# A change to a kernel

A Trainium2 kernel in raw Bass. Each change is traced through the code before it is run; then its result is given, and at the end why.

## The inputs

From the reference program:

~~~python
kernel_name = 'mk_flamingo_gated_d4_seqx_r8_4cd68b'
~~~

The reference program's inputs, by name, type and shape:

~~~text
x: float32 [16, 128, 128]
ctx_1024: float32 [16, 128, 128]
mask_1x1xSxS2_ik0: int32 [1, 1, 128, 128]
g_xattn: float32 [4]
g_ffn: float32 [4]
L0_ffn_Wr: float32 [128, 8]
L0_ffn_Wg: float32 [8, 128, 256]
L0_ffn_Wu: float32 [8, 128, 256]
L0_ffn_Wd: float32 [8, 256, 128]
L1_xattn_hW: float32 [128, 128]
L1_xattn_hb: float32 [128]
L1_xattn_cW: float32 [128, 128]
L1_xattn_cb: float32 [128]
L1_xattn_qW: float32 [128, 128]
L1_xattn_qb: float32 [128]
L1_xattn_kW: float32 [128, 128]
L1_xattn_kb: float32 [128]
L1_xattn_vW: float32 [128, 128]
L1_xattn_vb: float32 [128]
L1_xattn_oW: float32 [128, 128]
L1_xattn_ob: float32 [128]
L1_ffn_router_w: float32 [16, 128]
L1_ffn_bias: float32 [16]
L1_ffn_gate_w: float32 [16, 128, 128]
L1_ffn_up_w: float32 [16, 128, 128]
L1_ffn_down_w: float32 [16, 128, 128]
L1_ffn_sh_gate_w: float32 [128, 256]
L1_ffn_sh_up_w: float32 [128, 256]
L1_ffn_sh_down_w: float32 [256, 128]
L2_xattn_Wq: float32 [128, 128]
L2_xattn_bq: float32 [128]
L2_xattn_Wk: float32 [128, 128]
L2_xattn_bk: float32 [128]
L2_xattn_Wv: float32 [128, 128]
L2_xattn_bv: float32 [128]
L2_xattn_Wo: float32 [128, 128]
L2_xattn_bo: float32 [128]
L2_ffn_slot_init: float32 [64, 128]
L2_ffn_slot_scale: float32 [64, 1]
L2_ffn_w1: float32 [64, 256]
L2_ffn_b1: float32 [64]
L2_ffn_w2: float32 [64, 64]
L2_ffn_b2: float32 [64]
L2_ffn_gru_wih: float32 [384, 128]
L2_ffn_gru_whh: float32 [384, 128]
L2_ffn_gru_bih: float32 [384]
L2_ffn_gru_bhh: float32 [384]
L2_ffn_wv: float32 [128, 128]
L2_ffn_bv: float32 [128]
L2_ffn_wo: float32 [128, 128]
L2_ffn_bo: float32 [128]
L2_ffn_tau: float32 [1]
L3_xattn_w_q: float32 [128, 128]
L3_xattn_b_q: float32 [128]
L3_xattn_w_k: float32 [128, 128]
L3_xattn_b_k: float32 [128]
L3_xattn_w_v: float32 [128, 128]
L3_xattn_b_v: float32 [128]
L3_xattn_w_o: float32 [128, 128]
L3_xattn_b_o: float32 [128]
L3_ffn_gate_w: float32 [32, 128]
L3_ffn_gate_bias: float32 [32]
L3_ffn_w_gate: float32 [32, 64, 128]
L3_ffn_w_up: float32 [32, 64, 128]
L3_ffn_w_down: float32 [32, 128, 64]
L3_ffn_sh_gate: float32 [128, 128]
L3_ffn_sh_up: float32 [128, 128]
L3_ffn_sh_down: float32 [128, 128]
~~~

## The kernel

This version passes the check below. Parts that the changes do not touch are left out, as marked.

~~~python
from contextlib import ExitStack
import numpy as np
import concourse.bass as bass
from concourse import mybir
F32 = mybir.dt.float32
BF16 = mybir.dt.bfloat16
I32 = mybir.dt.int32
F32R = mybir.dt.float32r
ALU = mybir.AluOpType
ACT = mybir.ActivationFunctionType
AX = mybir.AxisListType
P = 128
NB = 16
GB = 4
NG = NB // GB
TG = GB * P
# ... lines 17 to 19 left out
TAKEN = 3.0e38
# ... lines 21 to 26 left out
SLOTS = 64
SLOT_HID = 64
SLOT_TOP = 8
MOE = {
    1: dict(E=8, F=256, SH=0, K=2, GK=0),
    3: dict(E=16, F=128, SH=256, K=4, GK=2),
    7: dict(E=32, F=64, SH=128, K=8, GK=4),
}
for _m in MOE.values():
    _m["NR"] = _m["E"] * _m["F"] // P
# ... lines 37 to 46 left out
SMALL = dict(
# ... lines 48 to 55 left out
    slot_init=(SLOTS, P), slot_scale=(SLOTS, 1), w1x=(P, SLOT_HID), w1m=(P, SLOT_HID),
    b1=(SLOT_HID, 1), w2=(SLOT_HID + 1, SLOTS), wih=(P, 3 * P), whh=(P, 3 * P),
# ... lines 58 to 69 left out
FIRST_N = PHASES + MOE[1]["E"]
# ... lines 71 to 84 left out
PLACE = Place()
# ... lines 86 to 88 left out
    def add(self, instruction):
        instruction.then_inc(self.sem, 1)
        self.n += 1
        return self.n
    def settle(self, n=None):
        self.eng.wait_ge(self.sem, self.n if n is None else n)
# ... lines 95 to 99 left out
def build(nc, small_d, const_d, constb_d, x_d, ctx_d, mask_d, moe_d, out_d, wrow_d):
    with ExitStack() as ctx:
        def sb(name, shape, dt=F32):
            return ctx.enter_context(nc.sbuf_tensor(name, shape, dt))
# ... lines 104 to 115 left out
        X = sb("X", [P, NB * P])
# ... lines 117 to 124 left out
        def S(name, a=0, b=None):
# ... lines 126 to 132 left out
        xhat = [sb(f"xhat{i}", [P, TG]) for i in range(2)]
# ... lines 134 to 146 left out
        class Area:
            def __init__(self):
                self.at = 0
            def at_tile(self, i, shape, of=shared):
                self.at = i * TG
                return self.tile(shape, of)
# ... lines 153 to 162 left out
        def token_tile(g, j):
            return X[:, bass.ds(g * TG + j * P, P)]
# ... lines 165 to 168 left out
        def norm_stats(st, g, negate=False):
# ... lines 170 to 175 left out
            if negate:
                nc.vector.tensor_scalar(neg_mean[:], mv[:, :, 0], -1.0, None, ALU.mult)
            nc.vector.tensor_scalar(var[:], mv[:, :, 1], LN_EPS, None, ALU.add).then_inc(sem("var_ready"), 1)
        def norm_apply(dve, g, s, h):
            dve.wait_ge(sem("rstd_ready"), s + 2)
            for j in range(GB):
                ins = nc.vector.tensor_scalar(xhat[h][:, j * P:(j + 1) * P], token_tile(g, j),
                                              mv[:, j, 0:1], rstd[:, j:j + 1], ALU.subtract, ALU.mult)
            ins.then_inc(sem("xhat_ready"), 1)
        def finish_dve(dve, g, s):
            dve.wait_ge(sem("yt_ready"), s)
            nc.vector.tensor_tensor(X[:, bass.ds(g * TG, TG)], X[:, bass.ds(g * TG, TG)], T[:],
# ... lines 188 to 195 left out
        def norm_pe(pe, s, h):
# ... lines 197 to 199 left out
            for j in range(GB):
                ins = nc.tensor.transpose(T[:, j * P:(j + 1) * P], xhat[h][:, j * P:(j + 1) * P], ident)
# ... lines 202 to 216 left out
        def weights_lo(eng, e, p, q, k, done):
            c = piece(p, q)
            eng.wait_ge(sem(f"w_hi{p}"), 2 * q + k + 1)
            e.tensor_tensor(w_lo[k][:, c], w_raw[k][:, c], w_hi[k][:, c].bitcast(F32), ALU.subtract)\
# ... lines 221 to 260 left out
        def p0_dve(dve, st):
# ... lines 262 to 271 left out
            def apply(g):
                dve.wait_ge(sem("p0_rstd"), g + 1)
                for j in range(GB):
                    ins = v.tensor_scalar(xhat0[g][:, j * P:(j + 1) * P], token_tile(g, j),
                                          mv0[:, g, j, 0:1], rstd0[:, g, j:j + 1], ALU.subtract, ALU.mult)
                ins.then_inc(sem("p0_xhat"), 1)
            def mask(g):
                dve.wait_ge(sem("p0_scores"), g + 1)
                v.tensor_tensor(sm[g][:].rearrange("p (j t) -> p j t", j=GB),
                                B[g][:].rearrange("p (j t) -> p j t", j=GB),
                                K("causal").unsqueeze(1).to_broadcast([P, GB, P]), ALU.mult)\
                    .then_inc(sem("p0_masked"), 1)
            def update(g):
                dve.wait_ge(sem("p0_out"), g + 1)
                x = X[:, g * TG:(g + 1) * TG]
                v.scalar_tensor_tensor(x, OUT0[g][:], tgate[:, 0:1], x, ALU.mult, ALU.add)\
# ... lines 288 to 343 left out
        slots = sb("slots", [SLOTS, P])
        mean_w = sb("mean_w", [SLOTS, 1])
        hs_t = sb("hs_t", [P, SLOTS])
        hs_half = sb("hs_half", [P, SLOTS])
        mean_t = sb("mean_t", [P, 1])
        b1x = sb("b1x", [SLOT_HID, 1])
        gh_rz = sb("gh_rz", [P, 2, SLOTS])
        gh_half = sb("gh_half", [P, SLOTS])
# ... lines 352 to 357 left out
        def setup_pe(pe, step):
# ... lines 359 to 364 left out
            elif step == 1:
# ... lines 366 to 370 left out
                nc.tensor.transpose(T[:, SLOTS:2 * SLOTS], slots[:], ident[0:SLOTS, 0:SLOTS])
                ins = mm(T[:, 2 * SLOTS:2 * SLOTS + 1], slots[:], mean_w[:], start=True, stop=True)
            else:
# ... lines 374 to 376 left out
                for c in range(3):
                    mm(T[:, SLOTS * (c + 1):SLOTS * (c + 2)], S("whh", c * P, (c + 1) * P), hs_t[:],
# ... lines 379 to 382 left out
        def setup_dve(dve, st):
# ... lines 384 to 387 left out
            st.add(v.memset(mean_w[:], 1.0 / SLOTS))
            st.settle()
            v.tensor_scalar(slots[:], S("slot_init"), S("slot_scale"), None, ALU.mult).then_inc(sem("setup_slots"), 1)
# ... lines 391 to 400 left out
            st.add(v.tensor_copy(hs_t[:], T[:, SLOTS:2 * SLOTS]))
            st.add(v.tensor_scalar(hs_half[:], T[:, SLOTS:2 * SLOTS], 0.5, None, ALU.mult))
            st.add(v.tensor_copy(mean_t[:], T[:, 2 * SLOTS:2 * SLOTS + 1]))
            st.settle()
            st.add(v.tensor_copy(bias2_in[0][:], bcols[:, 2:3].to_broadcast([P, P])))
            st.add(v.tensor_copy(bias2_in[1][:], S("ob").to_broadcast([P, P])))
# ... lines 407 to 413 left out
            for c in range(2):
                st.add(v.tensor_scalar(gh_rz[:, c, :], T[:, SLOTS * (c + 1):SLOTS * (c + 2)],
                                       brz[:, c:c + 1], None, ALU.add))
            st.add(v.tensor_scalar(gh_half[:], T[:, 3 * SLOTS:4 * SLOTS], S("bhh", 2, 3), 0.5, ALU.add, ALU.mult))
            st.add(v.tensor_scalar(bias2[:], T[:, 2 * P:3 * P], tgate[:, 2:3], None, ALU.mult))
# ... lines 419 to 421 left out
            for p, k in ((4, 3), (5, 4), (6, 5)):
                st.add(v.tensor_tensor(ybias[:, p:p + 1], bcols[:, k:k + 1], tgate[:, p:p + 1], ALU.mult))
            yield
            st.add(v.tensor_scalar(minus_r[:], ident, -1.0, None, ALU.mult))
            st.add(v.tensor_scalar(mtmp[:], mask_i[:], 0, None, ALU.is_equal))
            st.settle()
            st.add(v.tensor_scalar(maskb[:], mtmp[:].unsqueeze(1).to_broadcast([P, GB, P]), MASKED, None, ALU.mult))
            yield
            st.add(v.tensor_scalar(rtau[:], S("tau"), -1.0, None, ALU.mult))
# ... lines 431 to 435 left out
            st.add(v.reciprocal(rtau[:], rtau[:]))
# ... lines 437 to 440 left out
            st.settle()
            st.add(v.memset(vh[0][:, :, DK], 1.0))
            for k in range(2):
                st.add(v.memset(vc[0][k * HALF:(k + 1) * HALF, :, k * VW + DK], 1.0))
            st.settle()
            v.engine_nop().then_inc(sem("setup_done"), 1)
        SETUP_DVE = (2, 4, 6, 12, 14, 16, 17, 18, 19, 20)
        SETUP_PE = (4, 6, 12)
        area1 = Area()
        sg = [area1.tile([P, TG]) for i in range(ACTIVE)]
        bcs = [sb(f"bcs{i}", [P, TG])[:] for i in range(BROADCAST)]
        hid = [area1.tile([P, TG]) for i in range(HIDDEN)]
        x_hi0, x_hi0_r = two_views("x_hi0", [P, TG])
        x_lo0, x_lo0_r = two_views("x_lo0", [P, TG])
        x_hi = [x_hi0_r[:], area1.tile([P, TG], shared_r)]
        x_lo = [x_lo0_r[:], area1.tile([P, TG], shared_r)]
        k2, q2, v2, pr2, pn2, pt2, aq2, xr, xr_t = (area1.tile([P, TG]) for _ in range(9))
        mx2, nb2, rs2, ri2, var2, rstd2, neg_mean2, offset2 = (
            sb(n, [P, GB]) for n in ("mx2", "nb2", "rs2", "ri2", "var2", "rstd2", "neg_mean2", "offset2"))
        mv2 = sb("mv2", [P, GB, 2])
        R = B[5]
        SCALE2 = float(P) ** -0.5
        w_row = sb("w_row", [32, TG])
        route = {}
        for p, m in MOE.items():
            E, NGR = m["E"], m["E"] // m["EG"]
# ... lines 467 to 473 stand in the diff
                t.update(r1=sb(f"r1_{p}", [P, GB, E]))
            if m["GK"]:
                t.update(
# ... lines 477 to 490 stand in the diff
            yield
            for j in range(GB):
                st.add(nc.vector.match_replace(out=work[:, j, :], in_to_replace=rep[:, j, :],
                                               in_values=vals[:, j, :], imm_value=TAKEN))
            st.settle()
        def per_expert(a, E):
            return a.unsqueeze(2).to_broadcast([P, GB, E])
        def normed(dve, st, t, E, factor, eps):
# ... lines 499 to 506 stand in the diff
            v.scalar_tensor_tensor(t["comb"][:], t["w"][:], factor, per_expert(t["rec"][:], E),
                                   ALU.mult, ALU.mult).then_inc(sem("comb_ready"), 1)
        def logits_of(p):
            return T[:, 0:GB * MOE[p]["E"]].rearrange("p (j e) -> p j e", j=GB)
        def route_top2(dve, st, p, g):
            m, t, v = MOE[p], route[p], nc.vector
            E, k = m["E"], PLACE.no[p] + g
            dve.wait_ge(sem("logits"), k + 1)
            v.tensor_copy(t["vals"][:, :, 0:E], logits_of(p)).then_inc(sem("logits_read"), 1)
            dve.wait_ge(sem("logits_read"), k + 1)
            yield
# ... lines 518 to 528 stand in the diff
            m, t, v = MOE[p], route[p], nc.vector
            E, NGR = m["E"], m["E"] // m["EG"]
            dve.wait_ge(sem("logits_read"), PLACE.no[p] + g + 1)
            if (p, g) == (7, 0):
                st.add(v.tensor_scalar(t["sig"][:], t["sig"][:], 1.0, None, ALU.add))
                st.settle()
                st.add(v.reciprocal(t["sig"][:], t["sig"][:]))
                st.settle()
            st.add(v.tensor_tensor(t["s"][:].rearrange("p (j n) e -> p j (n e)", j=GB), t["sig"][:],
                                   S(f"rb{p}").unsqueeze(1).to_broadcast([P, GB, E]), ALU.add))
            st.settle()
            at = 0
            for d in (1, 2, 3):
                st.add(v.tensor_tensor(t["pair"][:, :, at:at + 4 - d], t["s"][:, :, 0:4 - d],
                                       t["s"][:, :, d:4], ALU.add))
                at += 4 - d
            st.settle()
            st.add(v.tensor_reduce(t["gv"][:, :, 0:NGR], t["pair"][:].rearrange("p (j n) e -> p j n e", j=GB),
                                   AX.X, ALU.max))
            st.settle()
            yield
            yield from top_k(st, t["gv"], t["m8"], t["grep"], t["gwork"], m["GK"])
# ... lines 551 to 574 stand in the diff
            return (route_groups if MOE[p]["GK"] else route_top2)(dve, st, p, g)
        class Stream:
            def __init__(self, phases, ride):
                self.groups = [(p, g) for p in phases for g in range(NG)]
                self.first, self.chunks, self.at, self.ride = [], [], {}, {}
                for G, (p, g) in enumerate(self.groups):
                    self.first.append(len(self.chunks))
                    self.chunks += [(G, i) for i in range(MOE[p]["NC"])]
                self.n0 = PLACE.n0[phases[0]]
                end = len(self.groups) - 1
                for G, (p, g) in enumerate(self.groups):
                    NC = MOE[p]["NC"]
                    to = self.groups[G + 1][0] if G < end else None
                    if G == end:
                        table = dict(xt=1, query=3, key=6, value=9, result=LAG + 3) if ride else dict(result=LAG + 2)
                    else:
                        table = dict(xt=1, logits=4, result=LAG + 3, turn=NC - 2 if MOE[to]["GK"] else NC - 3)
                    if (p, g) == (7, 0):
                        table.update(xt=1, logits=6)
                    if (p, g) == (1, 0):
                        table = dict(xt=8, logits=10, turn=NC)
                    for what, i in table.items():
                        self.at[what, self.first[G] + i] = G
                    if G < end:
                        self.at["stats", self.first[G] + NC - 7] = G
                if ride:
                    for g in range(NG):
# ... lines 602 to 685 left out
        def ride_dve(dve, st, g, what):
            v = nc.vector
            def js(a):
                return a.rearrange("p (j k) -> p j k", j=GB)
            if what == "stats":
# ... lines 691 to 696 left out
                v.tensor_scalar(neg_mean2[:], mv2[:, :, 0], -1.0, None, ALU.mult)
# ... lines 698 to 701 left out
            elif what == "max":
                dve.wait_ge(sem("ride_score"), g + 1)
                st.add(v.tensor_reduce(mx2[:], js(R[:]), AX.X, ALU.max))
                st.settle()
                v.tensor_scalar(nb2[:], mx2[:], -SCALE2, None, ALU.mult).then_inc(sem("ride_nb"), 1)
            elif what == "norm":
                dve.wait_ge(sem("ride_exp"), g + 1)
                st.add(v.reciprocal(ri2[:], rs2[:]))
                st.settle()
                v.tensor_tensor(js(pn2), js(pr2), ri2[:].unsqueeze(2).to_broadcast([P, GB, P]), ALU.mult)\
# ... lines 712 to 715 left out
            else:
                dve.wait_ge(sem("ride_out"), g + 1)
                dve.wait_ge(sem("ride_biased"), g + 1)
                x = X[:, g * TG:(g + 1) * TG]
                v.scalar_tensor_tensor(x, R[:], tgate[:, 2:3], x, ALU.mult, ALU.add).then_inc(sem("ride_updated"), 1)
                dve.wait_ge(sem("ride_updated"), g + 1)
        def ride_pool(pool, g, what):
            gp = nc.gpsimd
            if what == "power":
# ... lines 725 to 727 left out
                gp.tensor_tensor(offset2[:], neg_mean2[:], rstd2[:], ALU.mult).then_inc(sem("ride_offset"), 1)
            else:
                pool.wait_ge(sem("ride_xhat"), g + 1)
                x = X[:, g * TG:(g + 1) * TG].rearrange("p (j d) -> p j d", j=GB)
                gp.tensor_tensor(x, x, bias2[:].unsqueeze(1).to_broadcast([P, GB, P]), ALU.add)\
# ... lines 733 to 748 left out
        def turn_pe(pe, p):
            pe.wait_ge(sem("comb_ready"), PLACE.no[p] + 1)
            for j in range(GB):
                ins = nc.tensor.transpose(T[0:MOE[p]["E"], j * P:(j + 1) * P], route[p]["comb"][:, j, :], ident)
# ... lines 753 to 756 left out
        def scores_act(act, p, g=0):
            if MOE[p]["GK"]:
                act.wait_ge(sem("logits"), PLACE.no[p] + g + 1)
                nc.scalar.activation(route[p]["sig"][:], logits_of(p), ACT.Sigmoid)\
                    .then_inc(sem("logits_read"), 1)
            else:
                act.wait_ge(sem("shifted"), PLACE.no[p] + g + 1)
                nc.scalar.activation(route[p]["sig"][:], route[p]["r1"][:], ACT.Exp)\
                    .then_inc(sem("exp_ready"), 1)
        def turned_act(act, p, g=0):
# ... lines 767 to 770 left out
            nc.scalar.copy(w_row[0:MOE[p]["E"], :], T[0:MOE[p]["E"], :]).then_inc(sem("w_row_ready"), 1)
        def x_low_dve(dve, p):
            dve.wait_ge(sem("x_hi_ready"), PLACE.no[p] + 1)
            nc.vector.tensor_tensor(x_lo[0], xhat_t[0][:], x_hi[0].bitcast(F32), ALU.subtract)\
# ... lines 775 to 796 left out
        def stream_pe(pe, run):
# ... lines 798 to 810 left out
            def turn(p, g):
                pe.wait_ge(sem("comb_ready"), PLACE.no[p] + g + 1)
                for j in range(GB):
                    ins = nc.tensor.transpose(T[0:MOE[p]["E"], j * P:(j + 1) * P], route[p]["comb"][:, j, :], ident)
                ins.then_inc(sem("turned"), 1)
            def normed(s):
                pe.wait_ge(sem("xhat_ready"), s + 1)
                for j in range(GB):
                    ins = nc.tensor.transpose(T[:, j * P:(j + 1) * P], xhat[s % 2][:, j * P:(j + 1) * P], ident)
# ... lines 820 to 907 left out
        def stream_act(act, run):
            n0 = run.n0
            def apply(s, js):
                act.wait_ge(sem("offset_ready"), s)
                for j in js:
                    ins = nc.scalar.activation(xhat[s % 2][:, j * P:(j + 1) * P], token_tile(s % NG, j), ACT.Identity,
                                               bias=offset[:, j:j + 1], scale=rstd[:, j:j + 1])
                if GB - 1 in js:
# ... lines 916 to 972 left out
        def moe_sp(sp, p, g, between=None):
            m, k0 = MOE[p], PLACE.no[p]
            NR, E, PER = m["NR"], m["E"], m["PER"]
            sp.wait_ge(sem("w_row_ready"), k0 + g + 1)
            sp.dma_start(wrow_d[k0 + g, 0:E, :], w_row[0:E, :]).then_inc(sem("w_stored"), 16)
# ... lines 978 to 1013 left out
        def stream_pool(pool, run):
            n0 = run.n0
            gp = nc.gpsimd
            def power(s):
                pool.wait_ge(sem("var_ready"), s + 1)
                gp.tensor_tensor(rstd[:], var[:], minus_half[:], ALU.pow).then_inc(sem("rstd_ready"), 1)
                if run is STREAMS[0]:
                    pool.wait_ge(sem("rstd_ready"), s + 2)
                    gp.tensor_tensor(offset[:], neg_mean[:], rstd[:], ALU.mult).then_inc(sem("offset_ready"), 1)
            def apply(s, js):
# ... lines 1024 to 1026 left out
                for j in js:
                    ins = gp.tensor_scalar(xhat[s % 2][:, j * P:(j + 1) * P], token_tile(s % NG, j),
                                           mv[:, j, 0:1], rstd[:, j:j + 1], ALU.subtract, ALU.mult)
                if GB - 1 in js:
# ... lines 1031 to 1033 left out
            for n, (G, i) in enumerate(run.chunks):
                p, g = run.groups[G]
                m = MOE[p]
                if i >= m["SHARED"]:
# ... lines 1038 to 1041 left out
                    gp.tensor_tensor(hid[(n0 + n) % HIDDEN], hid[(n0 + n) % HIDDEN],
                                     bcs[(PLACE.k0[p] + r // m["PER"]) % BROADCAST], ALU.mult)\
# ... lines 1044 to 1057 left out
        def stream_dve(dve, st, run):
# ... lines 1059 to 1066 left out
            for n, (G, i) in enumerate(run.chunks):
# ... lines 1068 to 1076 left out
                nc.vector.tensor_tensor(hid[(n0 + n) % HIDDEN], sg[(n0 + n) % ACTIVE], up[:], ALU.mult)\
# ... lines 1078 to 1092 left out
                if H is not None and H + 1 < len(run.groups):
                    h = run.step(H + 1) % 2
                    dve.wait_ge(sem("x_hi_ready"), PLACE.no[run.groups[0][0]] + H + 2)
                    nc.vector.tensor_tensor(x_lo[h], T[:], x_hi[h].bitcast(F32), ALU.subtract)\
# ... lines 1097 to 1112 left out
        area4 = Area()
        SC, PT, PV = B[0:2], B[2], B[4:6]
        qh = [area4.at_tile(25 + i, [P, TG], shared_r) for i in range(HEAD_TILES)]
        kh = [area4.at_tile(23 + i, [P, TG], shared_r) for i in range(2)]
        k_each = [area4.at_tile(i, [P, HEAD_TILES, TG], shared_r) for i in (15, 9)]
        comp_hi = {"k": area4.at_tile(19, [P, TG], shared_r), "q": area4.at_tile(21, [P, TG], shared_r)}
        comp_lo = {"k": area4.at_tile(20, [P, TG], shared_r), "q": area4.at_tile(22, [P, TG], shared_r)}
        es = [area4.at_tile(13 + i, [P, TG]) for i in range(2)]
        pt = [area4.at_tile(i, [P, TG]) for i in range(2)]
        os = area4.at_tile(2, [P, TG])
        osb = area4.at_tile(5, [P, GB, HEADS, DK])
        oT = area4.at_tile(6, [P, TG])
        oc = area4.at_tile(7, [P, 2, HEADS // 2, DK])
# ... lines 1126 to 1162 left out
        def compact_dve(dve, p, g, kq):
            _, e, _, _ = runs(p)
            dve.wait_ge(sem(f"compact_hi_{kq}"), e + g + 1)
            nc.vector.scalar_tensor_tensor(comp_lo[kq][:], T[:], S(f"b{kq}{p}"), comp_hi[kq].bitcast(F32),
                                           ALU.add, ALU.subtract).then_inc(sem(f"compact_lo_{kq}"), 1)
# ... lines 1168 to 1220 left out
        def divided_dve(dve, st, p, q):
# ... lines 1222 to 1226 left out
            st.add(v.reciprocal(rden[:, 0:n], back[:, :, DK]))
            st.settle()
            dst = oc[:, :, 4 * (a - 2):4 * (a - 1), :] if coarse(p, a) else osb[:, :, 4 * a:4 * a + 4, :]
            v.tensor_tensor(dst, back[:, :, 0:DK].rearrange("p (x i) d -> p x i d", i=HEAD_TILES),
                            rden[:, 0:n].rearrange("p (x i) -> p x i", i=HEAD_TILES).unsqueeze(3)
                            .to_broadcast([P, n // 4, 4, DK]), ALU.mult).then_inc(sem("heads_osb_ready"), 1)
# ... lines 1233 to 1242 left out
                                  T[:, 0:2 * P].rearrange("p (y x n) -> p y x n", y=2, x=2))\
                .then_inc(sem("up_ready"), 1)
        def heads_turned_pe(pe, p, g):
            _, e, eq, _ = runs(p)
            pe.wait_ge(sem("heads_osb_ready"), eq + QUADS * (g + 1))
            for j in range(GB):
                ins = nc.tensor.transpose(T[:, j * P:(j + 1) * P],
                                          osb[:, j, :, :].rearrange("p n d -> p (n d)"), ident)
            ins.then_inc(sem("heads_oT_mm"), 1)
        def heads_turned_act(act, p, g):
            _, e, _, _ = runs(p)
            act.wait_ge(sem("heads_oT_mm"), e + g + 1)
            nc.scalar.copy(oT[:], T[:]).then_inc(sem("heads_oT_ready"), 1)
        def output_pe(pe, p, g):
            _, e, _, _ = runs(p)
            pe.wait_ge(sem("heads_oT_ready"), e + g + 1)
            nc.tensor.matmul(Y[:], S(f"Wo{p}"), oT[:], start=True, stop=True).then_inc(sem("y_ready"), 1)
        def group(c):
            return 4 + 2 * (c // NG), c % NG
        CYCLES = 2 * NG
        ALL = CYCLES * NU
        S4 = STEP[4]
        FIRST = dict(rows=4, key=8, query=10, result=12, value=14)
        LATER = dict(rows=10, key=8, query=11, result=13, value=4)
        SLOT_STEPS = dict(
            mm=((1, "sv", 3), (2, "xt", 2), (2, "y", 3), (3, "hid", 2), (4, "yt", 3), (5, "logit", 2), (10, "in", 2),
# ... lines 1269 to 1275 stand in the diff
            at = 0
            for c in range(2, 3 + NG):
                for t, what, d in steps:
                    if 0 <= c - d < NG:
                        at += 1
                        SLOT_COUNT[e, what, c - d] = at
        def slots_done(e, what, f):
            return sem(f"slots_{e}"), SLOT_COUNT[e, what, f]
        FINAL = dict(rows=1, key=8, query=11, result=15, value=4)
        ROUTE = dict(low=2, logits=3, exp=4, first=5, turn=12, row=13)
        def steps_of(c):
            return FIRST if c == 0 else LATER if c + 1 < CYCLES else FINAL
        def heads_pe(pe):
            mm = nc.tensor.matmul
            pe.wait_ge(sem("constb_loaded"), 16)
            def score(u):
                c, t = divmod(u, NU)
                p, g = group(c)
                a, j = divmod(t, GB)
                w, q = width(p, a), u // GB
                if j == 0:
                    pe.wait_ge(sem("heads_k_each"), q + 1)
                    pe.wait_ge(sem(f"heads_q{a}"), 16 * COPIES * (c + 1))
                if u >= 2:
                    pe.wait_ge(sem("heads_es_ready"), u - 1)
                else:
# ... lines 1302 to 1308 left out
            def shift(u):
                w = unit_width(u)
                pe.wait_ge(sem("max_ready"), u + 1)
                mm(SC[u % 2][0:w, 0:4 * w].rearrange("p (i k) -> p i k", i=HEAD_TILES), minus_r[0:w, 0:w],
                   mxh[u % 2][0:w, :].unsqueeze(2).to_broadcast([w, HEAD_TILES, w]),
# ... lines 1314 to 1344 left out
            def rows(c):
# ... lines 1346 to 1352 left out
                for j in range(GB):
                    ins = nc.tensor.transpose(T[:, tiles(j)], xhat[(c + 1) % 2][:, tiles(j)], ident)
# ... lines 1355 to 1364 left out
            for n in range(ALL + 3):
# ... lines 1366 to 1368 left out
                if 0 <= n - 1 < ALL:
                    shift(n - 1)
                if c < CYCLES:
# ... lines 1372 to 1376 left out
                    if t == 6 and c > NG:
                        if c < 3 + NG:
                            pe.wait_ge(*slots_done("dve", "x", c - 3))
# ... lines 1380 to 1382 left out
                    if t == 7 and c > 0:
                        if c > NG:
                            pe.wait_ge(sem("up_ready"), c - NG)
                        elif c >= 3:
                            pe.wait_ge(*slots_done("dve", "x", c - 3))
# ... lines 1388 to 1408 left out
                    if t == at["value"] and c + 1 < CYCLES:
                        if c == 0:
                            pe.wait_ge(sem("x_updated"), S4)
                        elif 3 <= c < 3 + NG:
                            pe.wait_ge(*slots_done("act", "ysb", c - 3))
# ... lines 1414 to 1426 left out
                for q in (n // GB - 2, n // GB - 3):
                    if 0 <= q < ALL // GB and back_at(q) == n:
                        if q % QUADS == 2 and 3 <= c <= 2 + NG:
                            pe.wait_ge(*slots_done("act", "at", c - 3))
# ... lines 1431 to 1435 left out
        def heads_act(act):
            for n in range(ALL + 3):
                c, t = divmod(n, NU)
                if c < CYCLES:
# ... lines 1440 to 1448 left out
                    if t == ROUTE["exp"] and c + 1 == CYCLES:
                        act.wait_ge(sem("logits"), PLACE.no[7] + 1)
                        nc.scalar.activation(route[7]["sig"][:], logits_of(7), ACT.Exp, scale=-1.0)\
# ... lines 1452 to 1527 left out
        def one_head_pool(pool, p, g, a, heads=range(HEAD_TILES)):
# ... lines 1529 to 1534 left out
            for i in heads:
                ins = nc.gpsimd.tensor_tensor(k_each[a % 2][:, i, cols], kh[a % 2][:, cols].bitcast(F32),
                                              K("rowmask")[:, i:i + 1].to_broadcast([P, TG * width(p, a) // P]),
                                              ALU.mult)
            if HEAD_TILES - 1 in heads:
                ins.then_inc(sem("heads_k_each"), 1)
        def heads_pool(pool):
            def power(s):
                pool.wait_ge(sem("var_ready"), s + 1)
                nc.gpsimd.tensor_tensor(rstd[:], var[:], minus_half[:], ALU.pow).then_inc(sem("rstd_ready"), 1)
            def power5(f):
                pool.wait_ge(sem("var5_ready"), f + 1)
                nc.gpsimd.tensor_tensor(rstd5[:], var5[:], minus_half[:], ALU.pow).then_inc(sem("rstd5_ready"), 1)
            after_down(pool, 3, NG - 1, HID_EARLY)
            one_head_pool(pool, 4, 0, 1, (0,))
            power(S4 + 1)
            one_head_pool(pool, 4, 0, 1, (1, 2, 3))
            for c in range(CYCLES):
                one_head_pool(pool, *group(c), 2)
                if c and c + 1 < CYCLES:
                    power(S4 + c + 1)
                one_head_pool(pool, *group(c), 3)
                if c >= NG:
                    weights_both(pool, 7, c - NG)
                if c + 1 < CYCLES:
                    one_head_pool(pool, *group(c + 1), 0)
                if c + 2 == CYCLES:
# ... lines 1562 to 1567 stand in the diff
            v = nc.vector
            def apply(s):
                dve.wait_ge(sem("rstd_ready"), s + 2)
                for j in range(GB):
                    ins = v.tensor_scalar(xhat[s % 2][:, tiles(j)], token_tile(s % NG, j),
                                          mv[:, j, 0:1], rstd[:, j:j + 1], ALU.subtract, ALU.mult)
                ins.then_inc(sem("xhat_ready"), 1)
            def divide(n):
                for q in (n // GB - 2, n // GB - 3):
                    if 0 <= q < ALL // GB and back_at(q) + 1 == n:
                        divided_dve(dve, st, group(q // QUADS)[0], q % (QUADS * NG))
            pieces = route_dve(dve, st, 7)
            for n in range(ALL):
                c, t = divmod(n, NU)
                at = steps_of(c)
                if t == 0:
                    st.restart()
                w = unit_width(n)
                dve.wait_ge(sem("heads_score_mm"), n + 1)
                v.tensor_reduce(mxh[n % 2][0:w, :], SC[n % 2][0:w, 0:4 * w].rearrange("p (i k) -> p i k", i=4),
                                AX.X, ALU.max).then_inc(sem("max_ready"), 1)
                if n == 0:
                    norm_stats(st, 1)
                if n == 2:
                    apply(S4 + 1)
                if t == 0 and c == 1:
                    v.memset(h5[SLOT_HID:SLOT_HID + 1, :], 1.0).then_inc(sem("ones_ready5"), 1)
# ... lines 1595 to 1598 left out
                if t == at["query"] + 1 and c + 1 < CYCLES:
                    compact_dve(dve, *group(c + 1), "q")
                if t == at["result"]:
                    finish_dve(dve, (c + NG - 1) % NG, S4 + c)
                if t == at["value"] and c + 1 < CYCLES:
                    values_dve(dve, *group(c + 1))
                slots_dve(dve, st, c, t)
                divide(n)
                if t == 5 and 0 < c < CYCLES - 1:
                    norm_stats(st, (c + 1) % NG)
                if t == 9 and 0 < c < CYCLES - 1:
                    apply(S4 + c + 1)
                if t == 10 and c + 2 == CYCLES:
                    norm_stats(st, 0)
                if t == 14 and c + 2 == CYCLES:
                    apply(S4 + CYCLES)
                if t == ROUTE["low"] and c + 1 == CYCLES:
                    x_low_dve(dve, 7)
                if t >= ROUTE["first"] and c + 1 == CYCLES:
                    next(pieces, None)
                if t == 14 and c + 1 == CYCLES:
                    norm_stats(st, 1)
            divide(ALL + 1)
        NS = GB * SLOTS
        def bank5(i, rows=P, cols=TG):
            return bcs[i][0:rows, 0:cols]
# ... lines 1625 to 1632 stand in the diff
        m85 = sb("m85", [P, GB, 8])
        tot5, rec5, var5, rstd5 = (sb(n, [P, GB]) for n in ("tot5", "rec5", "var5", "rstd5"))
        mv5 = sb("mv5", [P, GB, 2])
# ... lines 1636 to 1641 stand in the diff
                ins = nc.tensor.transpose(T[:, tiles(j)], ysb5[:, tiles(j)], ident)
            ins.then_inc(sem("slots_mm"), 1)
        def riding(c):
            return c - 2 if 2 <= c < 2 + NG else None
        def leaving(c):
            return c - 3 if 3 <= c < 3 + NG else None
        def slots_pe(pe, c, t):
            mm, f, old = nc.tensor.matmul, riding(c), leaving(c)
            if t == 1 and old is not None:
                pe.wait_ge(*slots_done("dve", "hn", old))
                for j in range(GB):
                    ins = mm(Z[0:SLOTS, tiles(j)], hn5[:, j * SLOTS:(j + 1) * SLOTS], wvo[:], start=True, stop=True)
                ins.then_inc(sem("slots_mm"), 1)
            if t == 2 and f is not None:
                if f:
                    pe.wait_ge(*slots_done("act", "sv", f - 1))
                pe.wait_ge(*slots_done("dve", "xhat", f))
                for j in range(GB):
                    ins = nc.tensor.transpose(Z[:, tiles(j)], xhat5[:, tiles(j)], ident)
                ins.then_inc(sem("slots_mm"), 1)
            if t == 2 and old is not None:
                pe.wait_ge(*slots_done("act", "sv", old))
                pe.wait_ge(*slots_done("act", "at", old))
                pe.wait_ge(sem("heads_osb_ready"), QUADS * (c - 1) + 3)
                for j in range(GB):
                    ins = mm(Y[:, tiles(j)], sv5[:, tiles(j)], at5[:, tiles(j)], start=True, stop=True)
                ins.then_inc(sem("slots_mm"), 1)
            if t == 3 and f is not None:
                pe.wait_ge(*slots_done("act", "xt", f))
                mm(Z[0:SLOT_HID, :], S("w1x"), xhat_t5, start=True, stop=True).then_inc(sem("slots_mm"), 1)
            if t == 5 and f is not None:
                pe.wait_ge(*slots_done("act", "hid", f))
                pe.wait_ge(sem("ones_ready5"), 2)
                for j in range(GB):
                    ins = mm(Z[:, j * SLOTS:(j + 1) * SLOTS], h5[:, tiles(j)], S("w2"), start=True, stop=True)
                ins.then_inc(sem("slots_mm"), 1)
            if t == 10 and f is not None:
                pe.wait_ge(*slots_done("dve", "al", f))
                for j in range(GB):
                    mm(Z[:, j * SLOTS:(j + 1) * SLOTS], xhat5[:, tiles(j)], al5[:, j, :], start=True, stop=True)
                mm(Z[:, NS:2 * NS], ones5[:], al5.rearrange("p j s -> p (j s)"), start=True, stop=True)\
                    .then_inc(sem("slots_mm"), 1)
            if t == 12 and f is not None:
                pe.wait_ge(*slots_done("dve", "gi", f))
                for k in range(2):
                    ins = mm(Z[:, k * NS:(k + 1) * NS], S("wih", k * P, (k + 1) * P), gi5, start=True, stop=True)
                ins.then_inc(sem("slots_mm"), 1)
            if t == 13 and f is not None:
                pe.wait_ge(*slots_done("dve", "rzx", f))
                mm(Z[:, 0:NS], S("wih", 2 * P, 3 * P), gi5, start=True, stop=True).then_inc(sem("slots_mm"), 1)
            if t == 14 and f is not None:
                pe.wait_ge(sem("heads_osb_ready"), QUADS * c + 2)
                for j in range(GB):
                    ins = nc.tensor.transpose(Y[0:SLOTS, tiles(j)], al5[:, j, :], ident)
                ins.then_inc(sem("slots_mm"), 1)
        def slots_act(act, c, t):
            f, old = riding(c), leaving(c)
            if t == 1 and old is not None:
                act.wait_ge(*slots_done("mm", "sv", old))
                nc.scalar.copy(sv5, Z[0:SLOTS, :]).then_inc(sem("slots_act"), 1)
            if t == 2 and f is not None:
                act.wait_ge(*slots_done("mm", "xt", f))
                nc.scalar.copy(xhat_t5, Z[:]).then_inc(sem("slots_act"), 1)
            if t == 2 and old is not None:
                act.wait_ge(*slots_done("mm", "y", old))
                if old:
                    act.wait_ge(*slots_done("mm", "yt", old - 1))
                nc.scalar.activation(ysb5, Y[:], ACT.Identity, bias=ybias[:, 5:6], scale=tgate[:, 5:6])\
                    .then_inc(sem("slots_act"), 1)
            if f is None:
                return
            if t == 3:
                act.wait_ge(*slots_done("mm", "hid", f))
                nc.scalar.activation(h5[0:SLOT_HID, :], Z[0:SLOT_HID, :], ACT.Gelu, bias=b1x[:])\
                    .then_inc(sem("slots_act"), 1)
            elif t == 7:
                act.wait_ge(*slots_done("dve", "shift", f))
                nc.scalar.activation(e5, e5, ACT.Exp, scale=rtau[:]).then_inc(sem("slots_act"), 1)
            elif t == 13:
                act.wait_ge(*slots_done("dve", "rzx", f))
                nc.scalar.activation(rz5, rz5, ACT.Tanh, scale=0.5).then_inc(sem("slots_act"), 1)
            elif t == 14:
                act.wait_ge(*slots_done("mm", "at", f))
                nc.scalar.copy(at5, Y[0:SLOTS, :]).then_inc(sem("slots_act"), 1)
            elif t == 15:
                act.wait_ge(*slots_done("dve", "nx", f))
                nc.scalar.activation(n5, t5[:], ACT.Tanh, bias=S("bih", 2, 3)).then_inc(sem("slots_act"), 1)
        def slots_dve(dve, st, c, t):
            v, f, old = nc.vector, riding(c), leaving(c)
            def bs(a):
                return a.unsqueeze(1).to_broadcast([P, GB, SLOTS])
            def js(a):
                return a.rearrange("p (j s) -> p j s", j=GB)
            if t == 0 and old is not None:
                dve.wait_ge(*slots_done("act", "n", old))
                st.add(v.scalar_tensor_tensor(js(d5), js(n5), -0.5, bs(hs_half[:]), ALU.mult, ALU.add))
                st.settle()
                st.add(v.scalar_tensor_tensor(hn5, rz5[:, 1, :], 1.0, d5, ALU.add, ALU.mult))
                st.settle()
                v.tensor_tensor(hn5, hn5, n5, ALU.add).then_inc(sem("slots_dve"), 1)
            if t == 4 and old is not None:
                dve.wait_ge(*slots_done("mm", "yt", old))
                x = X[:, old * TG:(old + 1) * TG]
                v.tensor_tensor(x, x, T[:], ALU.add).then_inc(sem("slots_dve"), 1)
                dve.wait_ge(*slots_done("dve", "x", old))
            if t == 14 and riding(c + 1) is not None and f is None:
# ... lines 1748 to 1754 stand in the diff
                                          ALU.subtract, ALU.mult)
# ... lines 1756 to 1792 stand in the diff
            elif t == 12:
                dve.wait_ge(*slots_done("mm", "gx", f))
                for k in range(2):
                    ins = v.tensor_tensor(js(rz5[:, k, :]), js(Z[:, k * NS:(k + 1) * NS]), bs(gh_rz[:, k, :]), ALU.add)
                ins.then_inc(sem("slots_dve"), 1)
            elif t == 14:
                dve.wait_ge(*slots_done("act", "rz", f))
                st.add(v.scalar_tensor_tensor(js(t5[:]), js(rz5[:, 0, :]), 1.0, bs(gh_half[:]), ALU.add, ALU.mult))
                st.settle()
                dve.wait_ge(*slots_done("mm", "gn", f))
                v.tensor_tensor(t5[:], t5[:], Z[:, 0:NS], ALU.add).then_inc(sem("slots_dve"), 1)
                if f + 1 < NG:
                    slots_stats(st, f + 1)
        def slots_stats(st, f):
            for j in range(GB):
                st.add(nc.vector.bn_stats(out=stats[:, j, :], in_=token_tile(f, j)))
            st.settle()
            for j in range(GB):
                st.add(nc.vector.bn_aggr(out=mv5[:, j, :], in_=stats[:, j, :]))
            st.settle()
            nc.vector.tensor_scalar(var5[:], mv5[:, :, 1], LN_EPS, None, ALU.add).then_inc(sem("var5_ready"), 1)
        block = ctx.enter_context(nc.Block())
        @block.sync
        def _(sp):
            for g in range(NG):
                c = slice(g * TG, (g + 1) * TG)
                sp.dma_start(X[:, c], x_d[:, c]).then_inc(sem(f"x_loaded{g}"), 16)
# ... lines 1820 to 1837 left out
            for g in range(NG - 1):
                sp.wait_ge(sem("x_updated"), LAST - NG + 1 + g)
                c = slice(g * TG, (g + 1) * TG)
                sp.dma_start(out_d[:, c], X[:, c]).then_inc(sem("stored"), 16)
            for h in range(2):
                sp.wait_ge(sem("last_x"), h + 1)
                c = slice(((NG - 1) * GB + 2 * h) * P, ((NG - 1) * GB + 2 * h + 2) * P)
                sp.dma_start(out_d[:, c], X[:, c]).then_inc(sem("stored"), 16)
            sp.wait_ge(sem("stored"), 16 * (NG + 1))
        @block.gpsimd
        def _(pool):
            gp = nc.gpsimd
            gp.memset(minus_half[:], -0.5).then_inc(sem("rstd_ready"), 1)
            for p, m in MOE.items():
                t = route[p]
                for part in (t["vals"], t["rep"]) + ((t["gv"], t["grep"]) if m["GK"] else ()):
# ... lines 1854 to 1901 left out
        def _(dve):
            st = Steps(dve, sem("dve_steps"))
# ... lines 1904 to 1911 left out
            for h in range(2):
                dve.wait_ge(sem("last_yt"), h + 1)
                x = X[:, ((NG - 1) * GB + 2 * h) * P:((NG - 1) * GB + 2 * h + 2) * P]
# ... lines 1915 to 1997 left out
~~~

## The check

Each version is built for the chip and then run in the instruction-level simulator with its race detector on. The run must end, and the outputs must be finite and agree with the reference within bounds. A version can fail by a data race, a semaphore race, a deadlock, NaN or inf, wrong values, a read of memory that it has not written, or a refusal by the build. The simulator fills memory that was never written with NaN and refuses most reads of bytes that still belong to an earlier tile.

## Change 1, to the kernel above

~~~diff
--- before.py
+++ after.py
@@ -467,7 +467,7 @@
             t = dict(
                 vals=sb(f"vals{p}", [P, GB, E + 8 - m["K"]]), rep=sb(f"rep{p}", [P, GB, 8]),
                 work=sb(f"work{p}", [P, GB, E + 8 - m["K"]]), m8=sb(f"m8_{p}", [P, GB, 8]),
-                msk=sb(f"msk{p}", [P, GB, E]), sig=sb(f"sig{p}", [P, GB, E]),
+                sig=sb(f"sig{p}", [P, GB, E]),
                 w=sb(f"w{p}", [P, GB, E]), tot=sb(f"tot{p}", [P, GB]), rec=sb(f"rec{p}", [P, GB]),
                 comb=sb(f"comb{p}", [P, GB, E]))
             if not m["GK"]:
@@ -477,14 +477,14 @@
                     s=sb(f"s{p}", [P, GB * NGR, 4]), pair=sb(f"pair{p}", [P, GB * NGR, 6]),
                     gv=sb(f"gv{p}", [P, GB, NGR + 8 - m["GK"]]), grep=sb(f"grep{p}", [P, GB, 8]),
                     gwork=sb(f"gwork{p}", [P, GB, NGR + 8 - m["GK"]]), gm=sb(f"gm{p}", [P, GB, NGR]),
-                    gz=sb(f"gz{p}", [P, GB, NGR]), ms=sb(f"ms{p}", [P, GB * NGR, 4]))
+                    gz=sb(f"gz{p}", [P, GB, NGR]), ms=sb(f"ms{p}", [P, GB * NGR, 4]) if p == 3 else None)
             route[p] = t
         def top_k(st, vals, m8, rep, work, k):
             for j in range(GB):
                 st.add(nc.vector.max(out=m8[:, j, :], in_=vals[:, j, :]))
             st.settle()
             if k < 8:
-                st.add(nc.vector.tensor_copy(rep[:, :, 0:k], m8[:, :, 0:k]))
+                st.add(nc.vector.tensor_reduce(rep[:, :, 0:k], m8[:, :, 0:k].unsqueeze(3), AX.X, ALU.max))
                 st.settle()
             else:
                 rep = m8
@@ -499,8 +499,9 @@
             v = nc.vector
             st.add(v.tensor_reduce(t["tot"][:], t["w"][:], AX.X, ALU.add))
             st.settle()
-            st.add(v.tensor_scalar(t["tot"][:], t["tot"][:], eps, None, ALU.add))
-            st.settle()
+            if eps:
+                st.add(v.tensor_scalar(t["tot"][:], t["tot"][:], eps, None, ALU.add))
+                st.settle()
             st.add(v.reciprocal(t["rec"][:], t["tot"][:]))
             st.settle()
             yield
@@ -518,11 +519,10 @@
             yield from top_k(st, t["vals"], t["m8"], t["rep"], t["work"], m["K"])
             v.tensor_tensor(t["r1"][:], t["vals"][:, :, 0:E], t["m8"][:, :, 0:1].to_broadcast([P, GB, E]),
                             ALU.subtract).then_inc(sem("shifted"), 1)
-            st.add(v.tensor_scalar(t["msk"][:], t["work"][:, :, 0:E], TAKEN, None, ALU.is_equal))
-            st.settle()
             yield
             dve.wait_ge(sem("exp_ready"), k + 1)
-            st.add(v.tensor_tensor(t["w"][:], t["sig"][:], t["msk"][:], ALU.mult))
+            st.add(v.scalar_tensor_tensor(t["w"][:], t["work"][:, :, 0:E], TAKEN, t["sig"][:],
+                                          ALU.is_equal, ALU.mult))
             st.settle()
             yield from normed(dve, st, t, E, 1.0, 0.0)
         def route_groups(dve, st, p, g):
@@ -551,24 +551,24 @@
             st.add(v.tensor_scalar(t["gm"][:], t["gwork"][:, :, 0:NGR], TAKEN, None, ALU.is_equal))
             st.settle()
             yield
-            fill = -1.0 if p == 3 else 0.0
-            gm = t["gm"][:].rearrange("p j n -> p (j n)").unsqueeze(2).to_broadcast([P, GB * NGR, 4])
-            st.add(v.tensor_tensor(t["ms"][:], t["s"][:], gm, ALU.mult))
-            if fill:
-                st.add(v.tensor_scalar(t["gz"][:], t["gm"][:], 1.0, -fill, ALU.subtract, ALU.mult))
-            st.settle()
-            vals = t["vals"][:, :, 0:E]
-            if fill:
-                gz = t["gz"][:].rearrange("p j n -> p (j n)").unsqueeze(2).to_broadcast([P, GB * NGR, 4])
-                st.add(v.tensor_tensor(t["ms"][:], t["ms"][:], gz, ALU.add))
-                st.settle()
-            st.add(v.tensor_scalar(vals, t["ms"][:].rearrange("p (j n) e -> p j (n e)", j=GB), 0.0, None, ALU.add))
+            def by_group(a):
+                return a.unsqueeze(3).to_broadcast([P, GB, NGR, 4])
+            s4 = t["s"][:].rearrange("p (j n) e -> p j n e", j=GB)
+            vals = t["vals"][:, :, 0:E].rearrange("p j (n e) -> p j n e", e=4)
+            gm = t["gm"][:]
+            if p == 3:
+                ms = t["ms"][:].rearrange("p (j n) e -> p j n e", j=GB)
+                st.add(v.tensor_tensor(ms, s4, by_group(gm), ALU.mult))
+                st.add(v.tensor_scalar(t["gz"][:], gm, 1.0, None, ALU.subtract))
+                st.settle()
+                st.add(v.tensor_tensor(vals, ms, by_group(t["gz"][:]), ALU.add))
+            else:
+                st.add(v.tensor_tensor(vals, s4, by_group(gm), ALU.mult))
             st.settle()
             yield
             yield from top_k(st, t["vals"], t["m8"], t["rep"], t["work"], m["K"])
-            st.add(v.tensor_scalar(t["msk"][:], t["work"][:, :, 0:E], TAKEN, None, ALU.is_equal))
-            st.settle()
-            st.add(v.tensor_tensor(t["w"][:], t["sig"][:], t["msk"][:], ALU.mult))
+            st.add(v.scalar_tensor_tensor(t["w"][:], t["work"][:, :, 0:E], TAKEN, t["sig"][:],
+                                          ALU.is_equal, ALU.mult))
             st.settle()
             yield from normed(dve, st, t, E, SCALE_ROUTED, 1e-20)
         def routing(dve, st, p, g):
@@ -1269,7 +1269,7 @@
                 (12, "gx", 2), (13, "gn", 2), (14, "at", 2)),
             act=((1, "sv", 3), (2, "xt", 2), (2, "ysb", 3), (3, "hid", 2), (7, "exp", 2), (13, "rz", 2), (14, "at", 2),
                  (15, "n", 2)),
-            dve=((0, "hn", 3), (1, "xhat", 2), (4, "x", 3), (6, "shift", 2), (8, "al", 2), (11, "gi", 2),
+            dve=((0, "hn", 3), (0, "xhat", 2), (4, "x", 3), (6, "shift", 2), (8, "al", 2), (11, "gi", 2),
                  (12, "rzx", 2), (14, "nx", 2)))
         SLOT_COUNT = {}
         for e, steps in SLOT_STEPS.items():
@@ -1562,6 +1562,7 @@
                     power(S4 + CYCLES)
                 if 1 <= c <= NG:
                     power5(c - 1)
+                    pool.wait_ge(*slots_done("dve", "xhat", c - 1))
                 if c + 1 < CYCLES:
                     one_head_pool(pool, *group(c + 1), 1)
         def heads_dve(dve, st):
@@ -1625,8 +1626,7 @@
         xhat5, xhat_t5, ysb5 = bank5(0), bank5(1), bank5(2)
         h5 = bank5(3, SLOT_HID + 1)
         at5, sv5 = bank5(4, SLOTS), bank5(5, SLOTS)
-        lg5, wk5, e5, al5, ws5, gi5 = (area4.at_tile(i, [P, 2, NS])[:, h, :] for i in (3, 4, 8) for h in range(2))
-        lg5, wk5, e5, al5 = (a.rearrange("p (j s) -> p j s", j=GB) for a in (lg5, wk5, e5, al5))
+        wk5, al5, ws5, gi5 = (area4.at_tile(i, [P, 2, NS])[:, h, :] for i in (3, 4) for h in range(2))
         rz5 = x_hi0.rearrange("p (c s) -> p c s", c=2)
         hn5 = x_lo0[:, 0:NS]
         t5 = sb("t5", [P, NS])
@@ -1636,6 +1636,7 @@
         ones5 = sb("ones5", [P, P])
         Z = B[3]
         n5, d5 = Z[:, 0:NS], Z[:, NS:2 * NS]
+        lg5, wk5, e5, al5 = (a.rearrange("p (j s) -> p j s", j=GB) for a in (n5, wk5, d5, al5))
         def result5_pe(pe, f):
             pe.wait_ge(*slots_done("act", "ysb", f))
             for j in range(GB):
@@ -1748,7 +1749,7 @@
                 slots_stats(st, c - 1)
             if f is None:
                 return
-            if t == 1:
+            if t == 0:
                 dve.wait_ge(sem("rstd5_ready"), f + 1)
                 for j in range(GB):
                     ins = v.tensor_scalar(xhat5[:, tiles(j)], token_tile(f, j), mv5[:, j, 0:1], rstd5[:, j:j + 1],
@@ -1756,37 +1757,33 @@
                 ins.then_inc(sem("slots_dve"), 1)
             elif t == 6:
                 dve.wait_ge(*slots_done("mm", "logit", f))
-                st.add(v.tensor_copy(lg5, js(Z[:, 0:NS])))
-                st.settle()
                 for j in range(GB):
                     st.add(v.max(out=m85[:, j, :], in_=lg5[:, j, :]))
+                st.settle()
+                for j in range(GB):
+                    st.add(v.match_replace(out=wk5[:, j, :], in_to_replace=m85[:, j, :],
+                                           in_values=lg5[:, j, :], imm_value=TAKEN))
                 st.settle()
                 v.tensor_tensor(e5, lg5, m85[:, :, 0:1].to_broadcast([P, GB, SLOTS]), ALU.subtract)\
                     .then_inc(sem("slots_dve"), 1)
-            elif t == 7:
-                for j in range(GB):
-                    st.add(v.match_replace(out=wk5[:, j, :], in_to_replace=m85[:, j, :],
-                                           in_values=lg5[:, j, :], imm_value=TAKEN))
-                st.settle()
-                st.add(v.tensor_scalar(wk5, wk5, TAKEN, None, ALU.is_equal))
             elif t == 8:
                 dve.wait_ge(*slots_done("act", "exp", f))
                 if f:
                     dve.wait_ge(*slots_done("mm", "at", f - 1))
                 st.settle()
-                st.add(v.tensor_tensor(al5, e5, wk5, ALU.mult))
-                st.settle()
-                st.add(v.tensor_reduce(tot5[:], al5, AX.X, ALU.add))
+                st.add(v.scalar_tensor_tensor(e5, wk5, TAKEN, e5, ALU.is_equal, ALU.mult))
+                st.settle()
+                st.add(v.tensor_reduce(tot5[:], e5, AX.X, ALU.add))
                 st.settle()
                 st.add(v.reciprocal(rec5[:], tot5[:]))
                 st.settle()
-                v.tensor_tensor(al5, al5, rec5[:].unsqueeze(2).to_broadcast([P, GB, SLOTS]), ALU.mult)\
+                v.tensor_tensor(al5, e5, rec5[:].unsqueeze(2).to_broadcast([P, GB, SLOTS]), ALU.mult)\
                     .then_inc(sem("slots_dve"), 1)
             elif t == 10:
                 dve.wait_ge(*slots_done("mm", "in", f))
-                st.add(v.tensor_scalar(ws5, Z[:, NS:2 * NS], 1e-8, None, ALU.add))
-                st.settle()
-                st.add(v.reciprocal(ws5, ws5))
+                st.add(v.tensor_scalar(d5, d5, 1e-8, None, ALU.add))
+                st.settle()
+                st.add(v.reciprocal(ws5, d5))
             elif t == 11:
                 st.settle()
                 v.tensor_tensor(gi5, Z[:, 0:NS], ws5, ALU.mult).then_inc(sem("slots_dve"), 1)
~~~

### Trace

1. Inventory, in diff order.
 - Route tiles: `msk` is dropped and `ms` exists only for p == 3.
 - `top_k`: the `rep` copy becomes a max-reduce over a unit axis.
 - `normed`: the eps add is skipped at eps 0.
 - `route_top2` and the end of `route_groups`: mask and multiply are fused into one `scalar_tensor_tensor`.
 - `route_groups`: `ms`/`gz`/`vals` are rebuilt on 4-D views.
 - `SLOT_STEPS`: "xhat" moves from t = 1 to t = 0.
 - `heads_pool`: a wait on `slots_dve` is added after `power5`.
 - Slot buffers: `lg5` and `e5` become the halves of PSUM `Z` (`n5`, `d5`); `wk5, al5, ws5, gi5` sit in area tiles 3 and 4, and tile 8 is left.
 - `slots_dve`: xhat at t 0; match_replace at t 6; t 7 removed; t 8 and t 10 work in PSUM.

2. `top_k`. Input `m8[:, :, 0:k].unsqueeze(3)` is [P, GB, k, 1] and output is [P, GB, k]. A max over one element is a copy. m8 is settled before it and rep after it. For k = 8, `rep = m8` as before.

3. `normed`. With eps 0.0, `tot` is reduced and settled, then `reciprocal` reads it. The removed settle belonged to the removed add. The p 3/7 calls pass 1e-20 and keep both.

4. `route_top2`. Does the fused op read settled operands? `work` comes from match_replace followed by `st.settle()` in `top_k`. `sig` comes from ScalarE, guarded by `exp_ready` k+1. The removed settle waited for `msk` only; the `r1` subtraction carries `shifted`, and exp_ready follows it. Values: (work == TAKEN) * sig equals the old pair. The yield count is unchanged.

5. `route_groups`. For p == 3, old gz = (gm-1)*1.0 and new gz = gm-1, the same. `ms` and `gz` are independent writes, then a settle, then vals = ms + gz. Old vals were ms + gz + 0.0. For p == 7, vals = s*gm directly, and `ms` (None) is never touched. Shapes: s4 is [P, 4, NGR, 4], vals the same with row stride E+8-K, gm broadcast on the last axis. Are three free dims legal for tensor_tensor? `divided_dve` already issues one on [P, n//4, 4, DK]. Hidden users of `msk` cannot be excluded, but every printed one is gone.

6. Semaphore counts for `slots_dve`. The table gives, c = 2: xhat0=1, shift=2, al=3, gi=4, rzx=5, nx=6. For c = 3: hn0=7, xhat1=8, x0=9, shift=10. In code at t == 0, the `old` branch increments for hn first, then falls to `if t == 0` and increments for xhat. At c = 6, hn3 then x3, with f None returning early. VectorE alone increments; table and code agree.

7. xhat at t 0, its inputs. It reads `mv5`, settled in `slots_stats` at t 14 of c-1, and `rstd5`, guarded by `rstd5_ready` f+1. It reads X group f; at c-1, t 13, `finish_dve` updates group (c-1+3)%4 = c-2 = f, before the stats at t 14 that also read it. At c = 2 that is group 0 from c = 1. Middle c = 4: group 2 finished at c = 3. Last c = 5: group 3 at c = 4.
 Overwrite of `xhat5`: its last reader is the "in" matmul of f-1, and VectorE waited for `mm`,"in" at t 10 of c-1.

8. New Pool wait: is there a cycle? At Pool cycle c (1..4), the order is one_head(c+1, 0), power5(c-1), wait for xhat(c-1), one_head(c+1, 1). VectorE reaches xhat(c-1) at cycle c+1, t 0, after `heads_score_mm` for n = 16(c+1). That score needs `heads_k_each` q+1 with q = 4(c+1), which is head-quad 0, produced before the wait. Quad 1 is first needed at t = 4.
 The hn part waits for act "n", issued in ScalarE step t 15 of cycle c. power5 itself needs var5 from t 14 of cycle c. At c = 1, stats(0) run at t 14 through the riding(c+1) branch; xhat(0) follows at c = 2. At c = 4, xhat(3) comes at c = 5. Printed lines show no cycle. The queue that loads `kh` and the `heads_q` tiles is left out, so whether a q0 load for c+1 sits behind a load that needs quad 1 consumed cannot be read.

9. PSUM operands. The Trainium skill's PSUM page says a VectorE instruction may take at most one tensor input from PSUM, and writes must be 4-byte.
 - `max`: PSUM in, SBUF out.
 - `match_replace`: in_values in PSUM, m85 in SBUF.
 - shift: lg5 PSUM, m85 SBUF, out PSUM.
 - t 8: wk5 SBUF, e5 PSUM; then al5 = e5 * rec5 (SBUF).
 - t 10: d5 in place; reciprocal to SBUF ws5.
 - t 11: Z PSUM, ws5 SBUF.
 All are fp32 with one PSUM tensor input. None is on GpSimd.

10. Bank Z: can two engines meet there? t 0: VectorE hn reads n5 and d5. t 1: sv matmul waits hn; ScalarE copies. t 2: xt matmul waits act sv(f-1). t 3: hid waits act xt. t 5: logit waits act hid. t 6: VectorE waits logit; max is settled, match_replace is settled, then the shift increments. t 7: ScalarE exp waits "shift", after both readers of the bank. t 8: VectorE waits "exp", and its last Z read (al5 multiply) carries the "al" increment. t 10: PE waits "al", writes both halves, VectorE waits "in". t 12: PE gx waits "gi", issued after the t 11 settle. Each handover has a wait.

11. Bytes of `lg5`/`e5` live range. Logits occupy Z[:, 0:256], untouched until "in" at t 10. Exponentials occupy Z[:, 256:512], written by the shift before exp reads them. The next hn rewrites d5 at t 0, long after its t 10 read. Could `start=True` in "in" damage data still wanted? al5 is already in SBUF; nothing in Z is wanted.

12. Same-engine hazards. t 6: m85 is settled before both readers. t 8: e5 masked, settle, reduce, settle, reciprocal, settle, multiply. wk5 is written at t 6 and settled; its t 8 read is settled before the next cycle. t 10: d5 add settled, ws5 reciprocal settled at t 11. Removing t 7 takes away only a settle and the conversion to 0/1, which the fused `is_equal` now does.

13. Tiles 3 and 4. Both were held by slot buffers before; al5 moves from tile 4 half 1 to tile 3 half 1, gi5 to tile 4 half 1. al5 is rewritten only after `mm`,"at" f-1, and gi5 for f+1 comes after VectorE waited "gn" of f. The halves are disjoint: 256 + 256 = 512 columns. Names: `Z`, `n5`, `d5` are defined before the new rearrange line, and the 2-D names are kept for `js(n5)` and the Tanh.

14. Weighing. No printed line gives a race, a stale read, an illegal operand or a changed value. The riskiest new accesses are the in-place exponentials in Z, closed by the "shift", "exp" and "al" waits, and the new Pool wait, closed by quad 0 being produced ahead of it. The remaining doubt is the unseen load order, which could only give a deadlock. The forecast is a pass.

Verdict before the run: it passes the check (chance of passing: 83 in 100).

### Result

The version passed the check. It also gave the right result on a Trainium2 chip.

## Why change 1 passed

A near version failed with a data race:

~~~text
PsumBankConflict: PSUM bank conflict (core 0): Activation READ(B3) and the earlier DVE READ(B3) both use PSUM bank 5, partitions 0-31, and nothing orders them: the earlier instruction is DVE instruction #733 and engine Activation is only synchronized with DVE instructions through #728.
Prior Instruction I-10576 : DVE MatchReplace out=[dt.float32@shared_set+1728:[[14848, 128], [1, 64]]] in=[dt.float32@m85_set+24:[[32, 128], [1, 8]], dt.float32@B3_set+192:[[512, 128], [1, 64]]] imm_value=3e+38  update:S[dve_steps]++1
[cut]
~~~

From that version to this one:

~~~diff
--- before.py
+++ after.py
@@ -1761,10 +1761,10 @@
                     st.add(v.max(out=m85[:, j, :], in_=lg5[:, j, :]))
                 st.settle()
+                for j in range(GB):
+                    st.add(v.match_replace(out=wk5[:, j, :], in_to_replace=m85[:, j, :],
+                                           in_values=lg5[:, j, :], imm_value=TAKEN))
+                st.settle()
                 v.tensor_tensor(e5, lg5, m85[:, :, 0:1].to_broadcast([P, GB, SLOTS]), ALU.subtract)\
                     .then_inc(sem("slots_dve"), 1)
-            elif t == 7:
-                for j in range(GB):
-                    st.add(v.match_replace(out=wk5[:, j, :], in_to_replace=m85[:, j, :],
-                                           in_values=lg5[:, j, :], imm_value=TAKEN))
             elif t == 8:
                 dve.wait_ge(*slots_done("act", "exp", f))
~~~

The easiest place to break was bank `Z = B[3]`, which now holds both the logits (`lg5`) and the exponentials (`e5`). ScalarE's `nc.scalar.activation(e5, e5, ACT.Exp, scale=rtau[:])` waits only for `slots_done("dve", "shift", f)`. Every VectorE access to that bank must therefore be finished when the shift's `.then_inc(sem("slots_dve"), 1)` fires.

Here the four `match_replace` reads of `lg5` stand before the shift. The `st.settle()` after them waits for their completion.

The near version issued the shift first and ran the `match_replace` loop under `elif t == 7`, where only `dve_steps` counted it. Its message fits. "Activation READ(B3)" meets the DVE MatchReplace #733, while Activation is synchronized only through #728, likely the shift. The input offset +192 is 3 × 64, so the named instruction is `j` = 3.

The columns differ, since ScalarE uses 256 to 511 and `lg5` uses 0 to 255. The rule goes by bank, and two reads count. The message states this, and the Trainium skill's PSUM page agrees: ScalarE and VectorE reads of one bank and quadrant collide even at disjoint columns. The chip result for this version is a right output; the near version on a chip is not run.

The trace in hindsight. The forecast was right. Step 10 decided it: "ScalarE exp waits "shift", after both readers of the bank", with the same step saying that `match_replace` is settled before the shift. That is exactly the order the near version lacked. The recount agrees: xhat0 = 1, shift = 2, then hn0 = 7, xhat1 = 8, x0 = 9, shift = 10; Pool's first quad for cycle c+1 is q = 4(c+1); the tile halves add up to 512 columns. Step 8 left one doubt on unprinted lines, the load order behind Pool's new wait on "xhat"; the pass settles that it does not deadlock. Step 5's doubt about unprinted uses of `msk` is settled too, since the kernel built and ran.

To carry over. When a buffer moves from SBUF into a PSUM bank that another engine also uses, check that every access to the bank, reads at other columns included, has completed before the increment that releases the other engine.
